# A change to a kernel

A Trainium2 kernel in raw Bass. Each change is traced through the code before it is run; then its result is given, and at the end why.

## The inputs

From the reference program:

~~~python
kernel_name = 'mk_pixart_seq_d4_seqx_r8_2205f4'
~~~

The reference program's inputs, by name, type and shape:

~~~text
x: float32 [32, 128, 128]
cond_1024: float32 [32, 128]
ctx_1024: float32 [32, 77, 128]
mask_BxS2_bf1: bool [32, 77]
mask_SxS_bk0: bool [128, 128]
L0_xcond_adaLN_W: float32 [128, 1152]
L0_xcond_adaLN_b: float32 [1152]
L0_xcond_norm1_w: float32 [128]
L0_xcond_qkv_W: float32 [128, 384]
L0_xcond_attn_out_W: float32 [128, 128]
L0_xcond_normc_w: float32 [128]
L0_xcond_cq_W: float32 [128, 128]
L0_xcond_ck_W: float32 [128, 128]
L0_xcond_cv_W: float32 [128, 128]
L0_xcond_co_W: float32 [128, 128]
L0_xcond_norm2_w: float32 [128]
L0_xcond_mlp_W1: float32 [128, 512]
L0_xcond_mlp_b1: float32 [512]
L0_xcond_mlp_W2: float32 [512, 128]
L0_xcond_mlp_b2: float32 [128]
L1_xcond_ln_gamma: float32 [128]
L1_xcond_ln_beta: float32 [128]
L1_xcond_Wq: float32 [128, 128]
L1_xcond_Wk: float32 [128, 128]
L1_xcond_Wv: float32 [128, 128]
L1_xcond_router_W: float32 [384, 3]
L1_xcond_router_b: float32 [3]
L1_xcond_e_w1: float32 [3, 384, 256]
L1_xcond_e_b1: float32 [3, 256]
L1_xcond_e_w2: float32 [3, 256, 128]
L1_xcond_e_b2: float32 [3, 128]
L1_xcond_gate_w1: float32 [384, 128]
L1_xcond_gate_b1: float32 [128]
L1_xcond_gate_w2: float32 [128, 128]
L1_xcond_gate_b2: float32 [128]
L1_xcond_out_w: float32 [128, 128]
L1_xcond_out_b: float32 [128]
L2_xcond_Wq: float32 [128, 128]
L2_xcond_bq: float32 [128]
L2_xcond_Wkv: float32 [128, 256]
L2_xcond_bkv: float32 [256]
L2_xcond_Wp: float32 [128, 128]
L2_xcond_bp: float32 [128]
L2_xcond_Wss_q: float32 [128, 256]
L2_xcond_bss_q: float32 [256]
L2_xcond_Wss_kv: float32 [128, 256]
L2_xcond_bss_kv: float32 [256]
L3_xcond_ln1_g: float32 [128]
L3_xcond_ln1_b: float32 [128]
L3_xcond_aff1_w: float32 [128, 256]
L3_xcond_aff1_b: float32 [256]
L3_xcond_ln2_g: float32 [128]
L3_xcond_ln2_b: float32 [128]
L3_xcond_aff2_w: float32 [128, 256]
L3_xcond_aff2_b: float32 [256]
L3_xcond_sa_qw: float32 [128, 128]
L3_xcond_sa_qb: float32 [128]
L3_xcond_sa_kw: float32 [128, 128]
L3_xcond_sa_kb: float32 [128]
L3_xcond_sa_vw: float32 [128, 128]
L3_xcond_sa_vb: float32 [128]
L3_xcond_sa_ow: float32 [128, 128]
L3_xcond_sa_ob: float32 [128]
L3_xcond_ca_qw: float32 [128, 128]
L3_xcond_ca_qb: float32 [128]
L3_xcond_ca_kw: float32 [128, 128]
L3_xcond_ca_kb: float32 [128]
L3_xcond_ca_vw: float32 [128, 128]
L3_xcond_ca_vb: float32 [128]
L3_xcond_ca_ow: float32 [128, 128]
L3_xcond_ca_ob: float32 [128]
L3_xcond_ffn_w1: float32 [128, 512]
L3_xcond_ffn_b1: float32 [512]
L3_xcond_ffn_w2: float32 [512, 128]
L3_xcond_ffn_b2: float32 [128]
~~~

## The kernel

This version passes the check below. Parts that the changes do not touch are left out, as marked.

~~~python
from contextlib import ExitStack
import numpy as np
import concourse.bass as bass
from concourse import mybir
F32 = mybir.dt.float32
F32R = mybir.dt.float32r
BF16 = mybir.dt.bfloat16
U8 = mybir.dt.uint8
U32 = mybir.dt.uint32
ALU = mybir.AluOpType
ACT = mybir.ActivationFunctionType
AX_X = mybir.AxisListType.X
B, S, D = 32, 128, 128
NH, HD = 16, 8
NG, NJ, TILE = 4, 4, 32
SK = 77
NE, RH, DFF = 3, 256, 512
EPS = 1e-5
HEAD_SCALE = float(HD) ** -0.5
L1_SCALE = float(D) ** -0.5
MASKED = -(2.0 ** 96)
QUAD = 4
PACKS = [
# ... lines 24 to 35 left out
    ("w_l3", [("l3_aff1", 2 * D), ("l3_aff1_b", 2), ("l3_aff2", 2 * D), ("l3_aff2_b", 2),
# ... lines 37 to 39 left out
              ("l3_w1", DFF), ("l3_b1", 4), ("l3_w2", 4 * D)]),
]
ROWS = ["l0_b2", "l2_ob", "l3s_ob", "l3c_ob", "l3_b2", "l1_ob", "l1_gb2", "l1_router_b"]
EARLY, LATE = ("w_ada", "w_l0", "w_mlp"), ("w_l2", "w_l3")
PACK_COLS = {p: sum(n for _, n in items) for p, items in PACKS}
NB = B // QUAD
NQ = 5 * NB
WAYS = 8
# ... lines 48 to 54 stand in the diff
    def wait_ge(self, sem, value):
        if value > self.met.get(id(sem), 0):
            self.engine.wait_ge(sem, value)
            self.met[id(sem)] = value
class Layer:
    def __init__(self, name, first, nk, mask):
        self.name, self.first, self.nk, self.mask = name, first, nk, mask
        self.rope = name == "l0"
        self.gated = name in ("l0", "l0c")
        self.wq, self.wk, self.wv, self.wo = (f"{name}_{s}" for s in "qkvo")
LAYERS = [Layer("l0", 0, S, "qk"), Layer("l0c", NB, SK, "kv"),
# ... lines 66 to 70 left out
        self.index, self.k, self.slot, self.kind, self.q, self.c = index, k, slot, kind, q, q % NB
# ... lines 72 to 76 left out
    for phase, (lo, hi) in enumerate(PHASES):
# ... lines 78 to 87 left out
    for i, (_, slot, kind, q) in enumerate(found):
# ... lines 89 to 92 left out
NORMS = norms()
NORM_OF = {(it.kind, it.q): it for it in NORMS}
# ... lines 95 to 106 left out
def expert_uses():
    uses = []
    for c in range(NC + 1):
        now, last = c < NC, c >= 1
        hidden = [("hid", c, k) for k in range(7)] if now else []
        uses += hidden[0:2]
        if last:
            uses += [("gate", c - 1, 0)]
        uses += hidden[2:4]
        if last:
            uses += [("mix", c - 1, 0)]
        uses += hidden[4:7]
# ... lines 119 to 133 stand in the diff
            return ctx.enter_context(nc.sbuf_tensor(name, shape, dt))
        def psum(name, shape):
            return ctx.enter_context(nc.psum_tensor(name, shape, F32))
        def sem(name):
            return ctx.enter_context(nc.semaphore(name))
        gates_hbm = nc.dram_tensor("gates_hbm", (3, B, D), F32, kind="Internal").ap()
        x = sb("x", [S, B, D])
        ctxT = sb("ctxT", [D, B, SK])
        normT = sb("normT", [D, B, S])
        packs = {p: sb("pack_" + p, [128, PACK_COLS[p]]) for p in ("const", "cond", "w_l1")}
        layers_w = sb("layers_w", [128, max(sum(PACK_COLS[p] for p in group) for group in (EARLY, LATE))])
        for group in (EARLY, LATE):
            at = 0
# ... lines 147 to 149 left out
        W = {}
        for p, items in PACKS:
            at = 0
# ... lines 153 to 158 left out
        R = {name: rows_bc[:, k, :] for k, name in enumerate(ROWS)}
# ... lines 160 to 177 left out
        g_bc = [shared[:, B * SK // 2 + i * QUAD * D:B * SK // 2 + (i + 1) * QUAD * D] for i in range(2)]
        xkn = [shared[:, i * QUAD * SK:(i + 1) * QUAD * SK] for i in range(3)]
        ctx_tok = [shared[:, 3 * QUAD * SK + i * QUAD * D:3 * QUAD * SK + (i + 1) * QUAD * D] for i in range(3)]
# ... lines 181 to 183 left out
        mv = [[sb(f"mv{f}{i}", [128, QUAD, 2]) for i in range(2)] for f in range(2)]
        logv = [sb(f"logv{f}", [128, QUAD]) for f in range(2)]
        rst = [[sb(f"rst{f}{i}", [128, QUAD]) for i in range(2)] for f in range(2)]
        xh = [sb(f"xh{f}", [128, QUAD, D]) for f in range(2)]
        hat = sb("hat", [128, QUAD * S])
        gated = [sb(f"gated{i}", [128, QUAD * D]) for i in range(2)]
# ... lines 190 to 193 left out
        VCOLS = QUAD * NH * TILE
# ... lines 195 to 204 left out
        scores = psum("scores", [128, NG, 512])
        row_scores = psum("row_scores", [128, 2, 512])
        turn_bank, av_bank = psum("turns", [128, 512]), psum("weighed", [128, 512])
        banks = [scores[:, j, :] for j in range(NG)] + [row_scores[:, j, :] for j in range(2)] + [turn_bank[:, :], av_bank[:, :]]
        nat_cols, attn_cols, max_cols = slice(0, 2 * S), slice(2 * S, 3 * S), slice(3 * S, 3 * S + S // 2)
        ld = {key: sem("ld_" + key) for key in ["mask_qk", "mask_kv", "ctx", "neg_row", "rows", "gate_rows"]
              + [p_ for p_, _ in PACKS] + [f"x{c}" for c in range(NB)]
              + [f"g{i}" for i in range(2)] + [f"ctx_tok{i}" for i in range(3)]}
        pack_of = {name: p_ for p_, items in PACKS for name, _ in items}
        stored, gates_stored = sem("stored"), sem("gates_stored")
        def L(name):
# ... lines 216 to 222 stand in the diff
        qr_done, v_done, qblk_done, kblk_r_done = sem("qr_done"), sem("v_done"), sem("qblk_done"), sem("kblk_r_done")
        rows_in, rows_done, max_done = sem("rows_in"), sem("rows_done"), sem("max_done")
        hi_done, lo_done, negm_turned, nblk_done = sem("hi_done"), sem("lo_done"), sem("negm_turned"), sem("nblk_done")
        scores_done, shifted, exp_done, av_done = sem("scores_done"), sem("shifted"), sem("exp_done"), sem("av_done")
        pair_done, nat_done, rden_done, attn_done = sem("pair_done"), sem("nat_done"), sem("rden_done"), sem("attn_done")
        attn_turned, attnT_done, wo_done, wo_read = sem("attn_turned"), sem("attnT_done"), sem("wo_done"), sem("wo_read")
        x_gated, x_biased, ffn_biased = sem("x_gated"), sem("x_biased"), sem("ffn_biased")
        mlp_in, mlp_act, mlp_out, mlp_read, mlp_delta, mlp_added = (
            sem("mlp_" + s) for s in ("in", "act", "out", "read", "delta", "added"))
        anchors_in, anchors_mm, anchors_done = sem("anchors_in"), sem("anchors_mm"), sem("anchors_done")
        a_stats, a_aggr, a_var, a_rstd, a_xhat, a_back, a_nx = (
            sem("a_" + s) for s in ("stats", "aggr", "var", "rstd", "xhat", "back", "nx"))
        a_proj, a_qkv, a_scores, a_max, a_exp, a_rden, a_pn, a_pturned, a_pT, a_ev_mm, a_ev = (
            sem("a_" + s) for s in ("proj", "qkv", "scores", "max", "exp", "rden", "pn", "pturned", "pT", "ev_mm", "ev"))
        a_logits, a_logged, a_rmax, a_rexp, a_rr, a_probs = (
            sem("a_" + s) for s in ("logits", "logged", "rmax", "rexp", "rr", "probs"))
        sig_c_done, silu_c_done = sem("sig_c_done"), sem("silu_c_done")
        mod_mm, mod_done, fold_in, fold_mm, fold_done = (sem("mod_mm"), sem("mod_done"), sem("fold_in"), sem("fold_mm"),
# ... lines 241 to 244 left out
        ffn_in, ffn_act, ffn_out, ffn_x = sem("ffn_in"), sem("ffn_act"), sem("ffn_out"), sem("ffn_x")
        l2mod = {n: sb(n + "_mod", [128, 2, B]) for n in MODS}
        l2A = {n: sb(n + "A", [128, B]) for n in MODS}
        l3B = {n: sb(n + "B", [128, B]) for n in ("l3_1", "l3_2")}
        silu_c, sig_c = sb("silu_c", [128, B]), sb("sig_c", [128, B])
        def affine(it):
            seqs = slice(it.c * QUAD, (it.c + 1) * QUAD)
            if it.kind in ("l0", "l0c", "l0m"):
                i = ("l0", "l0c", "l0m").index(it.kind)
                return l0A[i][:, seqs], l0mod[:, 3 * i, seqs], dve_setup, DVE_AT[f"l0A{i}"]
            if it.kind in ("l2k", "l2"):
                n = {"l2k": "l2k", "l2": "l2q"}[it.kind]
                return l2A[n][:, seqs], l2mod[n][:, 1, seqs], mod_done, 2 * len(MODS)
            n = {"l3s": "l3_1", "l3f": "l3_2"}[it.kind]
            return l2A[n][:, seqs], l3B[n][:, seqs], mod_done, 2 * len(MODS)
        def quad(t, c):
            return t[:, c * QUAD:(c + 1) * QUAD, :].rearrange("p b s -> p (b s)")
        def norm_source(it, s):
# ... lines 263 to 268 stand in the diff
            return xkn[it.c % 3] if it.kind == "l2k" else xn[it.q % 3]
        def by_seq(t):
            return t.rearrange("p (b s) -> p b s", b=QUAD)
        def kv_source(q):
            layer, c = layer_of(q), q % NB
            if layer.name in ("l0c", "l3c"):
                return quad(ctxT, c)
            return xkn[c % 3] if layer.name == "l2" else xn[q % 3]
        def x_after(q):
            return (x_gated if layer_of(q).gated else wo_read), q + 1
        def x_before(q):
            if q < NB:
                return ld[f"x{q}"], 16
            return (e_added, NC) if layer_of(q).name == "l2" else x_after(q - NB)
        def norm_source_ready(it):
# ... lines 284 to 291 stand in the diff
            return (rope_done, 2 * q + 2) if layer_of(q).rope else (k_done, q - NB + 1)
        mq, lift_q, neg_f, live_rows = (p[0][:, i, :] for i in range(4))
        gates, gate_rows = p[1][0:B, 0:3, :], p[1][0:B, 3:6, :]
        USES = expert_uses()
        USE_AT = {u: k for k, u in enumerate(USES)}
        E_FREED = {"hid": lambda c, k: (e_hid, 7 * c + k + 1), "mix": lambda c, i: (e_in, 2 * c + i + 1),
                   "gate": lambda c, i: (e_gz, c + 1)}
        def expert_bank(what, c, k):
            return banks[USE_AT[what, c, k] % 6]
        def expert_bank_freed(what, c, k):
            at = USE_AT[what, c, k]
            if at < 6:
                return a_probs, B
            before, c0, k0 = USES[at - 6]
            return E_FREED[before](c0, k0)
        half = lambda t, i: t[:, PAIR * i:PAIR * (i + 1), :]
        flat = lambda t: t.rearrange("p a b -> p (a b)")
        four = lambda i, k: p[i][:, NJ * k:NJ * (k + 1), :]
        e_sigs = [[half(four(0, k), i) for k in range(2)] for i in range(2)]
        e_gate_h = [half(four(0, 2), i) for i in range(2)]
        e_gates = [half(four(0, 3), i) for i in range(2)]
        e_gzs = [half(four(1, 0), i) for i in range(2)]
        e_deltas = [half(four(1, 1), i) for i in range(2)]
        e_mix_in = [flat(four(1, 2 + i)[:, 0:NE, :]) for i in range(2)]
        e_mix = [[qblk[h][:, i * S:(i + 1) * S] for i in range(2)] for h in range(2)]
        e_mixed_out = [half(by_seq(hat[:, :]), i) for i in range(2)]
        e_h = [[work[:, k, i * PAIR * S:(i + 1) * PAIR * S] for k in range(2 * NE)] for i in range(2)]
        mlp_h = [[work[:, 4 * i + f, :] for f in range(4)] for i in range(2)]
        h_anchor, g_anchor, r_anchor = (sb("h_anchor", [128, 6, B]), sb("g_anchor", [128, 1, B]),
                                        sb("r_anchor", [128, NE, B]))
        b2_rows = sb("b2_rows", [128, NE * D])
        router_in, b2_in = p[0][:, 0, 0:NE * B], p[0][:, 1:1 + NE, :]
        fold_rows = [rot[0][:, k * D:(k + 1) * D] for k in range(len(FOLDS))]
        probs = sb("probs", [128, B, NE])
        a_buf = [four(w_ // 4, w_ % 4) for w_ in range(WAYS)]
# ... lines 327 to 340 stand in the diff
            w.wait_ge(ld["cond"], 16)
            for c in range(9):
                mm = e.matmul(turn_bank[:, c * B:(c + 1) * B], W["l0_ada"][:, c * 128:(c + 1) * 128], condT,
                              start=True, stop=True)
            mm.then_inc(pe_setup, 1)
            for i in range(3):
                at = (3 * i + 2) * D
                mm = e.matmul(row_scores[0:B, 0, i * D:(i + 1) * D], condT, W["l0_ada"][:, at:at + D], start=True, stop=True)
            mm.then_inc(pe_setup, 1)
            w.wait_ge(ld["const"], 16)
# ... lines 351 to 353 left out
            e.matmul(av_bank[:, S:2 * S], live_rows, ident, start=True, stop=True).then_inc(pe_setup, 1)
# ... lines 355 to 416 left out
            def rows(n, h):
# ... lines 418 to 431 left out
                for i in range(2):
                    at = slice(TILE * (2 * h + i), TILE * (2 * h + i + 1))
# ... lines 434 to 447 left out
            def exact(n):
# ... lines 449 to 454 left out
                for g in range(NG):
                    at = slice(TILE * g, TILE * (g + 1))
# ... lines 457 to 460 left out
            def shift(n):
# ... lines 462 to 464 left out
                for g in range(NG):
                    at = slice(TILE * g, TILE * (g + 1))
# ... lines 467 to 470 left out
            def weigh(n):
# ... lines 472 to 475 left out
                w.wait_ge(pair_done, n)
                for g in range(NG):
                    i2, i1 = divmod(g, 2)
                    for j in range(NJ):
                        at = q % 2 * VCOLS + (s * NH + g * NJ + j) * TILE + (0 if i1 else 16)
# ... lines 481 to 483 left out
                mm.then_inc(av_done, 1)
            def turn_pair(n):
                w.wait_ge(pair_done, n + 1)
# ... lines 487 to 490 left out
                mm.then_inc(nat_done, 1)
            def turn_attn(n):
                w.wait_ge(attn_done, n + 1)
# ... lines 494 to 499 stand in the diff
                def scores_read(t):
                    qi, cl = divmod(t, QUAD)
                    if cl == 0 and qi + 2 in quads:
# ... lines 503 to 508 left out
                    if t in norm_at:
                        w.wait_ge(ln_scaled, norm_at[t].index + 1)
                    if cl == 2 and qi - 2 in quads:
                        w.wait_ge(wo_read, qi - 1)
# ... lines 513 to 519 left out
                for t in range(4 * lo - 16, 4 * hi + TAIL):
# ... lines 521 to 542 left out
                    w.wait_ge(exp_done, max(min(2 * t + 1, 8 * hi), 8 * lo))
# ... lines 544 to 550 left out
                        project_v(qi + 1)
                    if cl == 3 and qi + 3 in quads:
                        project_q(qi + 3)
                    if t in norm_at:
# ... lines 555 to 560 stand in the diff
                w.wait_ge(max_done, 8 * q)
# ... lines 562 to 584 stand in the diff
            for c in range(6):
                mm = e.matmul(banks[0][:, c * B:(c + 1) * B],
                              W["l1_w1"][:, 2 * NE * RH + c * 128:2 * NE * RH + (c + 1) * 128], condT,
                              start=True, stop=True)
            mm.then_inc(anchors_mm, 1)
            e.matmul(banks[1][:, 0:B], W["l1_gw1"][:, 2 * D:3 * D], condT, start=True, stop=True).then_inc(anchors_mm, 1)
            w.wait_ge(anchors_in, NE)
            e.matmul(banks[2][:, 0:NE * B], W["ones"], router_in, start=True, stop=True).then_inc(anchors_mm, 1)
            for k in range(6):
                mm = e.matmul(banks[3 + k // 4][:, k % 4 * D:(k % 4 + 1) * D], W["l1_w2T"][:, k * D:(k + 1) * D], W["l1_ow"],
                              start=True, stop=True)
            mm.then_inc(anchors_mm, 1)
            w.wait_ge(anchors_in, 2 * NE)
# ... lines 598 to 642 left out
            for what, c, k in USES:
                i = c % 2
                bank = expert_bank(what, c, k)
                freed, value = expert_bank_freed(what, c, k)
                if what == "hid":
# ... lines 648 to 650 left out
                    for part, src in ((0, nx), (1, ev)):
                        at = part * NE * RH + (k - 1) * 128
                        weight = W["l1_w1"][:, at:at + 128] if k else W["l1_gw1"][:, part * D:(part + 1) * D]
                        mm = e.matmul(bank[:, 0:cols], weight, src, start=(part == 0), stop=(part == 1))
                elif what == "mix":
                    w.wait_ge(freed, value)
# ... lines 657 to 662 left out
                else:
                    w.wait_ge(freed, value)
# ... lines 665 to 668 left out
            w.wait_ge(e_hid, 7 * NC)
            w.wait_ge(e_in, 2 * NC)
            w.wait_ge(e_gz, NC)
# ... lines 672 to 679 stand in the diff
                f = it.family
                w.wait_ge(*norm_source_ready(it))
                w.wait_ge(ln_stats[f], it.k)
                for s in range(QUAD):
                    mm = e.bn_stats(bn[f][0:it.n, s, :], norm_source(it, s))
                mm.then_inc(ln_bn[f], 1)
                w.wait_ge(ln_bn[f], it.k + 1)
                w.wait_ge(ln_xhat, BEFORE2[it.index] + 1)
                for s in range(QUAD):
                    mm = e.bn_aggr(mv[f][it.k % 2][0:it.n, s, :], bn[f][0:it.n, s, :])
                mm.then_inc(ln_stats[f], 1)
            w.wait_ge(ld["const"], 16)
            e.tensor_copy(ident_bf[:, :], ident).then_inc(dve_setup, 1)
            e.tensor_copy(ones_bf[:, :], W["ones"]).then_inc(dve_setup, 1)
            e.tensor_copy(select[:, :, :], W["slot_rows"].unsqueeze(2).to_broadcast([128, QUAD, S])).then_inc(dve_setup, 1)
            w.wait_ge(pe_setup, PE_AT["l0mod"])
            e.tensor_tensor(l0mod[:, :, :], turn_bank[:, 0:9 * B].rearrange("p (c b) -> p c b", c=9),
                            W["l0_ada_b"][:, 0:9].unsqueeze(2).to_broadcast([128, 9, B]), ALU.add).then_inc(dve_setup, 1)
# ... lines 698 to 739 left out
            def scale_normed(it):
                scale, _, ready, value = affine(it)
# ... lines 742 to 752 left out
            def rotate(q, which):
                live = 0 if which == 0 else 1
                dst = (q_of, k_of)[which][q % 3]
                proj, freed = ((proj_q, (qblk_done, 4 * (q - 3) + 4)), (proj_k, (scores_done, 4 * (q - 3) + 4)))[which]
# ... lines 757 to 763 left out
            def take_q(q):
# ... lines 765 to 772 left out
                else:
                    bias = W[layer.name + "_qb"]
# ... lines 775 to 795 left out
            def normalise(n, quads):
# ... lines 797 to 805 left out
                e.tensor_tensor(attn[i][:, :, :], nat[:, :, 0:HD], rden[i][:, :].unsqueeze(2).to_broadcast([128, NH, HD]),
                                ALU.mult).then_inc(attn_done, 1)
            def take_attn(n):
                q, s = divmod(n, QUAD)
                w.wait_ge(attn_turned, n + 1)
                w.wait_ge(wo_done, q - 1)
                e.tensor_copy(attnT[q % 2][:, s * S:(s + 1) * S], turn_bank[:, attn_cols]).then_inc(attnT_done, 1)
            def residual(q):
# ... lines 814 to 826 stand in the diff
                for t in range(4 * lo - 16, 4 * hi + TAIL):
                    qi, cl = divmod(t, QUAD)
                    if t - 3 in jobs:
                        normalise(t - 3, quads)
                    if t - 4 in jobs:
                        take_attn(t - 4)
                    if t + 5 in jobs:
                        row_max(t + 5, 0)
                    for family in range(2):
                        if (t, family) in STATS_AT[phase]:
                            take_stats(STATS_AT[phase][t, family])
                    if cl == 3 and qi + 1 in quads:
                        spread_max(qi + 1)
                    if t + 5 in jobs:
                        row_max(t + 5, 1)
                    if cl == 0 and qi + 2 in quads and layer_of(qi + 2).rope:
                        rotate(qi + 2, 1)
                    if cl == 1 and qi + 3 in quads and layer_of(qi + 3).name == "l3c":
                        take_x(qi + 3)
                    if cl == 2 and qi - 2 in quads:
                        residual(qi - 2)
                    if cl == 2 and qi + 1 in quads:
                        split_max(qi + 1)
                    if cl == 3 and qi + 3 in quads:
                        if layer_of(qi + 3).rope:
                            rotate(qi + 3, 0)
                        else:
# ... lines 854 to 871 stand in the diff
            for k in range(NE):
                e.tensor_scalar(router_in[:, k * B:(k + 1) * B], condT, W["l1_router"][:, 2 * NE + k:2 * NE + k + 1], None,
                                ALU.mult).then_inc(anchors_in, 1)
            for k in range(NE):
                e.tensor_scalar(b2_in[:, k, :], W["ones"], W["l1_b2"][:, k:k + 1], None, ALU.mult).then_inc(anchors_in, 1)
            w.wait_ge(anchors_mm, 2)
            e.tensor_tensor(g_anchor[:, 0, :], banks[1][:, 0:B], W["l1_gb1"].to_broadcast([128, B]),
                            ALU.add).then_inc(anchors_done, 1)
            w.wait_ge(anchors_mm, 3)
            e.tensor_tensor(r_anchor[:, :, :], banks[2][:, 0:NE * B].rearrange("p (r b) -> p r b", r=NE),
                            R["l1_router_b"][:, 0:NE].unsqueeze(2).to_broadcast([128, NE, B]), ALU.add).then_inc(anchors_done, 1)
            w.wait_ge(anchors_mm, 4)
            e.tensor_copy(W["l1_w2T"][:, 0:4 * D], banks[3]).then_inc(anchors_done, 1)
            e.tensor_copy(W["l1_w2T"][:, 4 * D:6 * D], banks[4][:, 0:2 * D]).then_inc(anchors_done, 1)
            w.wait_ge(anchors_mm, 5)
            e.tensor_tensor(b2_rows[:, :].rearrange("p (r d) -> p r d", r=NE),
                            banks[5][:, 0:NE * D].rearrange("p (r d) -> p r d", r=NE),
                            R["l1_ob"].unsqueeze(1).to_broadcast([128, NE, D]), ALU.add).then_inc(anchors_done, 1)
# ... lines 890 to 959 left out
            def expert_hidden(c, k):
# ... lines 961 to 968 left out
                for h in range(PAIR):
                    b = c * PAIR + h
                    done = e.scalar_tensor_tensor(dst[:, h * S:(h + 1) * S], bank[:, h * S:(h + 1) * S],
# ... lines 972 to 978 left out
            def expert_mix(c, h):
# ... lines 980 to 985 left out
                at = 2 * (2 * c + h)
                e.tensor_scalar(e_mix[h][0], e_mix_in[i][:, 0:D], probs[:, b, 0:1], None, ALU.mult).then_inc(e_step, 1)
                w.wait_ge(e_step, at + 1)
                e.scalar_tensor_tensor(e_mix[h][1], e_mix_in[i][:, D:2 * D], probs[:, b, 1:2], e_mix[h][0],
                                       ALU.mult, ALU.add).then_inc(e_step, 1)
                w.wait_ge(e_step, at + 2)
                w.wait_ge(e_delta, c - 1)
                e.scalar_tensor_tensor(e_mixed_out[i][:, h, :], e_mix_in[i][:, 2 * D:3 * D], probs[:, b, 2:3], e_mix[h][1],
                                       ALU.mult, ALU.add).then_inc(e_mixed, 1)
            for c in range(NC + 1):
# ... lines 996 to 1001 left out
                if c < NC:
                    for k in range(4, 7):
                        expert_hidden(c, k)
# ... lines 1005 to 1014 stand in the diff
            def root(it):
                f, i = it.family, it.k % 2
                w.wait_ge(ln_stats[f], it.k + 1)
                w.wait_ge(ln_rstd[f], it.k)
                w.wait_ge(pool_setup, 1)
                e.activation(logv[f][0:it.n, :], mv[f][i][0:it.n, :, 1], ACT.Ln, bias=eps_col[0:it.n, 0:1]).then_inc(ln_log[f], 1)
                w.wait_ge(ln_log[f], it.k + 1)
                w.wait_ge(ln_xhat, BEFORE2[it.index] + 1)
                e.activation(rst[f][i][0:it.n, :], logv[f][0:it.n, :], ACT.Exp, scale=-0.5).then_inc(ln_rstd[f], 1)
# ... lines 1024 to 1028 left out
            def take_k(q):
# ... lines 1030 to 1034 left out
                if layer.mask == "kv":
                    done = e.copy(k_of[q % 3][:, 0:cols], scores[:, 0, 0:cols])
                else:
                    done = e.activation(k_of[q % 3][:, 0:cols], scores[:, 0, 0:cols], ACT.Identity,
                                        bias=W[layer.name + "_kb"])
                done.then_inc(k_done, 1)
            def take_v(q):
                nk = layer_of(q).nk
                at = q % 2 * VCOLS + 16
# ... lines 1044 to 1048 left out
            def exponentiate(n, h):
# ... lines 1050 to 1052 left out
                w.wait_ge(av_done, n - 1)
                w.wait_ge(gates_stored, 16)
                e.activation(p[n % 2][0:nk, 8 * h:8 * h + 8, :],
                             scores[0:nk, 2 * h:2 * h + 2, :].rearrange("p g (j q) -> p (g j) q", j=NJ), ACT.Exp,
                             bias=hide, scale=HEAD_SCALE).then_inc(exp_done, 1)
            def take_pair(n):
                w.wait_ge(av_done, n + 1)
                w.wait_ge(nat_done, n - 1)
                e.copy(pair[n % 2][:, :, :], av_bank[:, 0:2 * S].rearrange("p (c s) -> p c s", c=2)).then_inc(pair_done, 1)
            def attention(phase):
                lo, hi = PHASES[phase]
                jobs, quads, norm_at = range(4 * lo, 4 * hi), range(lo, hi), NORM_AT[phase]
                for t in range(4 * lo - 16, 4 * hi + TAIL):
# ... lines 1066 to 1071 stand in the diff
                            exponentiate(t, h)
                    if cl == 0 and qi + 2 in quads and not layer_of(qi + 2).rope:
                        take_k(qi + 2)
                    if cl == 2 and qi + 1 in quads:
                        take_v(qi + 1)
                    if t - 1 in jobs:
                        take_pair(t - 1)
                    it = norm_at.get(t + 4)
                    if it and not it.family:
# ... lines 1081 to 1094 stand in the diff
                for b, k, ps, t in ways:
                    w.wait_ge(a_aggr, b + 1)
                    e.activation(a_small["a_lnv"][k][:, :], a_small["a_mv"][k][:, 1:2], ACT.Ln,
                                 bias=eps_col[:, 0:1]).then_inc(a_var, 1)
# ... lines 1099 to 1102 left out
                for b, k, ps, t in ways:
                    w.wait_ge(a_back, b + 1)
                    e.activation(normT[:, b, :], ps[:, 0:S], ACT.Identity, bias=W["l1_beta"],
# ... lines 1106 to 1113 left out
                for b, k, ps, t in ways:
                    w.wait_ge(a_rmax, b + 1)
                    e.activation(a_small["a_re"][k][:, :], a_small["a_lg"][k][:, :], ACT.Exp,
                                 bias=a_small["a_rm"][k][:, 0:1],
                                 accum_out=a_small["a_rsum"][k][:, :]).then_inc(a_rexp, 1)
            e.activation(sig_c[:, :], condT, ACT.Sigmoid).then_inc(sig_c_done, 1)
            def expert_sigmoid(c, k):
# ... lines 1121 to 1124 left out
                for h in range(PAIR):
                    b = c * PAIR + h
                    done = e.activation(e_sigs[i][k % 2][:, h, :], bank[:, h * S:(h + 1) * S], ACT.Sigmoid,
                                        bias=anchor[:, chunk, b:b + 1])
                done.then_inc(e_sig, 1)
# ... lines 1130 to 1137 left out
                    e.activation(e_gates[(c - 1) % 2], e_gzs[(c - 1) % 2], ACT.Sigmoid).then_inc(e_gate, 1)
                if c < NC:
                    for k in range(4, 7):
                        expert_sigmoid(c, k)
# ... lines 1142 to 1149 stand in the diff
                e.memset(v[:, :], 0.0).then_inc(pool_zeroed, 1)
            def place_ones(times):
                w.wait_ge(pool_zeroed, times)
                e.memset(v[:, 16:16 + 2 * VCOLS].rearrange("p (h c) -> p h c", c=TILE)[:, :, HD:HD + 1],
# ... lines 1154 to 1157 left out
            w.wait_ge(ld["const"], 16)
            def spread_q(n):
                q, s = divmod(n, QUAD)
                ready, value = q_ready(q)
                w.wait_ge(ready, value)
                w.wait_ge(scores_done, n - 1)
                e.tensor_tensor(qblk[n % 2][:, :].rearrange("p (j s) -> p j s", j=NJ),
                                q_of[q % 3][:, s * S:(s + 1) * S].unsqueeze(1).to_broadcast([128, NJ, S]),
                                W["own_head"].unsqueeze(2).to_broadcast([128, NJ, S]), ALU.mult).then_inc(qblk_done, 1)
            def spread_k(n):
# ... lines 1168 to 1172 left out
                e.tensor_tensor(kblk_r[n % 2][:, 0:NJ * nk].rearrange("p (j k) -> p j k", j=NJ),
                                k_of[q % 3][:, s * nk:(s + 1) * nk].unsqueeze(1).to_broadcast([128, NJ, nk]),
                                W["own_head"].unsqueeze(2).to_broadcast([128, NJ, nk]), ALU.mult).then_inc(kblk_r_done, 1)
            def add_rotated(q, which):
                dst = (q_of, k_of)[which][q % 3]
                w.wait_ge(rope_half, 4 * q + 2 * which + 2)
                e.tensor_tensor(dst, dst, rot[which][:, :], ALU.add).then_inc(rope_done, 1)
            def normalise_x(it):
# ... lines 1181 to 1190 stand in the diff
                w.wait_ge(ln_scaled, it.index + 1)
                if it.kind in ("l2k", "l2", "l0", "l0c", "l3s"):
                    w.wait_ge(proj_v, it.q - 2)
                    w.wait_ge(proj_q, it.q - 2)
                    w.wait_ge(proj_k, it.q - 2)
                e.tensor_tensor(by_seq(norm_target(it)), by_seq(hat[:, 0:it.cols]),
                                shift.unsqueeze(2).to_broadcast([128, QUAD, it.n]), ALU.add).then_inc(ln_done, 1)
            def add_rows(c, row, done):
                xs = x[:, c * QUAD:(c + 1) * QUAD, :]
                e.tensor_tensor(xs, xs, R[row].unsqueeze(1).to_broadcast([128, QUAD, D]), ALU.add).then_inc(done, 1)
            def add_gated(q):
                w.wait_ge(wo_read, q + 1)
                w.wait_ge(ln_xhat, NORM_OF[layer_of(q).name, q].index + 1)
                xs = quad(x, q % NB)
                e.tensor_tensor(xs, xs, gated[q % 2][:, :], ALU.add).then_inc(x_gated, 1)
            def attention(phase):
                lo, hi = PHASES[phase]
                jobs, quads, norm_at = range(4 * lo, 4 * hi), range(lo, hi), NORM_AT[phase]
                for t in range(4 * lo - 16, 4 * hi + TAIL):
                    qi, cl = divmod(t, QUAD)
                    if t + 1 in jobs:
                        spread_q(t + 1)
                    if t + 6 in jobs:
                        spread_k(t + 6)
                    if cl == 0 and qi + 2 in quads and layer_of(qi + 2).rope:
                        add_rotated(qi + 2, 0)
                    if cl == 1 and qi + 2 in quads and layer_of(qi + 2).rope:
                        add_rotated(qi + 2, 1)
                    if t - 1 in norm_at:
                        shift_normed(norm_at[t - 1])
                    if t + 1 in norm_at:
                        normalise_x(norm_at[t + 1])
                        if norm_at[t + 1].kind == "l3f":
                            w.wait_ge(ln_xhat, norm_at[t + 1].index + 1)
                            add_rows(norm_at[t + 1].c, "l3_b2", ffn_biased)
                    if cl == 1 and qi in quads and not layer_of(qi).gated:
                        layer = layer_of(qi)
                        w.wait_ge(fold_done, len(FOLDS))
                        if layer.name == "l3c":
                            w.wait_ge(raw_turned, qi % NB + 1)
                        else:
                            w.wait_ge(ln_xhat, NORM_OF[layer.name, qi].index + 1)
# ... lines 1233 to 1243 stand in the diff
                w.wait_ge(e_gate, c + 1)
                e.tensor_tensor(e_deltas[c % 2], e_mixed_out[c % 2], e_gates[c % 2], ALU.mult).then_inc(e_delta, 1)
                w.wait_ge(e_delta, c + 1)
                e.tensor_tensor(xs, xs, e_deltas[c % 2], ALU.add).then_inc(e_added, 1)
# ... lines 1248 to 1250 left out
            attention(1)
        def sync_program(e):
            w = Waits(e)
            e.dma_start(packs["const"][:, :], a["const"]).then_inc(ld["const"], 16)
            e.dma_start(x[:, 0:QUAD, :], a["x_tok"][:, 0:QUAD, :]).then_inc(ld["x0"], 16)
            e.dma_start(packs["cond"][:, :], a["cond"]).then_inc(ld["cond"], 16)
            e.dma_start(packs["w_ada"], a["w_ada"]).then_inc(ld["w_ada"], 16)
            e.dma_start(mask_qk[:, :], a["mask_qk"]).then_inc(ld["mask_qk"], 16)
            e.dma_start(mask_kv[:, :], a["mask_kv"]).then_inc(ld["mask_kv"], 16)
            e.dma_start(gate_rows, a["gate_rows"].unsqueeze(0).to_broadcast([B, 3, D])).then_inc(ld["gate_rows"], 16)
            for c in range(1, NB):
                seqs = slice(c * QUAD, (c + 1) * QUAD)
                e.dma_start(x[:, seqs, :], a["x_tok"][:, seqs, :]).then_inc(ld[f"x{c}"], 16)
                if c == 1:
                    e.dma_start(packs["w_l0"], a["w_l0"]).then_inc(ld["w_l0"], 16)
            e.dma_start(ctxT[:, :, :], a["ctxT"]).then_inc(ld["ctx"], 16)
# ... lines 1267 to 1269 left out
            for g in range(NG):
                e.dma_start(neg_row[TILE * g:TILE * g + 1, :, :], neg_bk_bf[:, :]).then_inc(ld["neg_row"], 16)
            e.dma_start(packs["w_mlp"], a["w_mlp"]).then_inc(ld["w_mlp"], 16)
# ... lines 1273 to 1284 stand in the diff
            for name in LATE:
                e.dma_start(packs[name], a[name]).then_inc(ld[name], 16)
            for c in range(NB):
                if c >= 3:
                    w.wait_ge(ln_xhat, NORM_OF["l2k", 2 * NB + c - 3].index + 1)
                seqs = slice(c * QUAD, (c + 1) * QUAD)
                e.dma_start(by_seq(ctx_tok[c % 3][0:SK, :]), a["ctx_tok"][:, seqs, :]).then_inc(ld[f"ctx_tok{c % 3}"], 16)
            for c in range(NB):
                seqs = slice(c * QUAD, (c + 1) * QUAD)
                w.wait_ge(ffn_x, c + 1)
# ... lines 1295 to 1298 left out
        def _(e):
            tensor_program(e)
        @block.vector
        def _(e):
            vector_program(e)
        @block.scalar
        def _(e):
            scalar_program(e)
        @block.gpsimd
        def _(e):
            pool_program(e)
        @block.sync
        def _(e):
# ... lines 1312 to 1336 left out
def kernel(**inputs):
# ... lines 1338 to 1359 left out
    w1 = z("L1", "e_w1").transpose(1, 0, 2).reshape(3 * D, NE * RH)
# ... lines 1361 to 1400 left out
~~~

## The check

Each version is built for the chip and then run in the instruction-level simulator with its race detector on. The run must end, and the outputs must be finite and agree with the reference within bounds. A version can fail by a data race, a semaphore race, a deadlock, NaN or inf, wrong values, a read of memory that it has not written, or a refusal by the build. The simulator fills memory that was never written with NaN and refuses most reads of bytes that still belong to an earlier tile. The race detector takes semaphore waits and drains, with what follows from them, as order. Queue order serves between TensorE's matmuls and transposes, except in the row-tile case below; on another engine it does not order a compute instruction's write after an earlier compute instruction's read, whatever the distance. It also counts as data races, when nothing orders them, two engines on one PSUM bank and 32-partition quadrant, reads included; two matmuls from different row tiles of one tiling mode into one bank and quadrant; and two Pool instructions in which different Q7 cores both read or both write the same 16 partitions, the cores being counted from each operand's start partition. A wait on an engine's compute instruction covers its earlier compute instructions. Most reads of SBUF or PSUM bytes last written under another tensor's name are refused, padding included.

## Change 1, to the kernel above

~~~diff
--- before.py
+++ after.py
@@ -48,7 +48,7 @@
 PAIR = 2
 NC = B // PAIR
 PHASES = [(0, 2 * NB), (2 * NB, NQ)]
-TAIL = 13
+TAIL = 2 * NB + 2
 class Waits:
     def __init__(self, engine):
         self.engine, self.met = engine, {}
@@ -119,15 +119,12 @@
         if last:
             uses += [("mix", c - 1, 1)]
     return uses
-def mlp_uses():
-    uses = [(0, f) for f in range(4)]
-    for c in range(NB):
-        if c + 1 < NB:
-            uses += [(c + 1, f) for f in range(4)]
-        uses.append((c, 4))
-    return uses
-MLP_USES = mlp_uses()
-MLP_AT = {u: k for k, u in enumerate(MLP_USES)}
+def gate_uses():
+    uses = [(4 * (q + 2) + 2, q // NB, q % NB) for q in range(2 * NB)]
+    uses += [(8 * NB + 2 * c + 3, 2, c) for c in range(NB)]
+    return sorted(uses)
+GATE_USES = gate_uses()
+GATE_AT = {(g, c): k for k, (_, g, c) in enumerate(GATE_USES)}
 def build(nc, a, out_x):
     with ExitStack() as ctx:
         def sb(name, shape, dt=F32):
@@ -216,7 +213,7 @@
             return ld[pack_of[name]]
         dve_setup, pe_setup, pool_setup, pool_zeroed = sem("dve_setup"), sem("pe_setup"), sem("pool_setup"), sem("pool_zeroed")
         ln_bn, ln_stats, ln_log, ln_rstd = ([sem(f"{s}{f}") for f in range(2)] for s in ("ln_bn", "ln_stats", "ln_log", "ln_rstd"))
-        ln_xhat, ln_turned, ln_scaled, ln_done = sem("ln_xhat"), sem("ln_turned"), sem("ln_scaled"), sem("ln_done")
+        ln_centred, ln_xhat, ln_turned, ln_scaled, ln_done = sem("ln_centred"), sem("ln_xhat"), sem("ln_turned"), sem("ln_scaled"), sem("ln_done")
         raw_turned, raw_done = sem("raw_turned"), sem("raw_done")
         proj_q, proj_k, proj_v = sem("proj_q"), sem("proj_k"), sem("proj_v")
         rope_half, rope_done, q_done, k_done = sem("rope_half"), sem("rope_done"), sem("q_done"), sem("k_done")
@@ -263,6 +260,8 @@
             if it.kind == "l2k":
                 return ctx_tok[it.c % 3][0:SK, s * D:(s + 1) * D]
             return x[:, it.c * QUAD + s, :]
+        def norm_sources(it):
+            return by_seq(ctx_tok[it.c % 3][0:SK, :]) if it.kind == "l2k" else x[:, it.c * QUAD:(it.c + 1) * QUAD, :]
         def norm_target(it):
             if it.kind in ("l0m", "l3f"):
                 return quad(normT, it.c)
@@ -284,8 +283,19 @@
             if it.kind == "l2k":
                 return ld[f"ctx_tok{it.c % 3}"], 16 * (it.c // 3 + 1)
             return x_after(it.q) if it.family else x_before(it.q)
-        def gate_ready(k):
-            return ld[f"g{k % 2}"], 16 * (k // 2 + 1)
+        def gate_ready(g, c):
+            return ld[f"g{GATE_AT[g, c] % 2}"], 16 * (GATE_AT[g, c] // 2 + 1)
+        def gate_of(g, c):
+            return g_bc[GATE_AT[g, c] % 2]
+        def gate_used(k):
+            _, g, c = GATE_USES[k]
+            return (mlp_delta, c + 1) if g == 2 else (wo_read, g * NB + c + 1)
+        def first_layer_at(t, hi):
+            c, rest = divmod(t - 4 * hi, 2)
+            return c if rest == 0 and 0 <= c < NB else None
+        def second_layer_at(t, hi):
+            c, rest = divmod(t - 4 * hi - 3, 2)
+            return c if rest == 0 and 0 <= c < NB else None
         def q_ready(q):
             return (rope_done, 2 * q + 1) if layer_of(q).rope else (q_done, q - NB + 1)
         def k_ready(q):
@@ -327,14 +337,8 @@
         a_small = {name: [sb(f"{name}{w}", [128, n]) for w in range(WAYS)] for name, n in (
             ("a_stat", 6), ("a_mv", 2), ("a_lnv", 1), ("a_rst", 1), ("a_m", 1), ("a_den", 1), ("a_rd", 1),
             ("a_lg", NE), ("a_rm", 1), ("a_re", NE), ("a_rsum", 1), ("a_rrr", 1))}
-        def mlp_bank(c, f):
-            return banks[MLP_AT[c, f] % 8]
-        def mlp_bank_freed(c, f, act_done, freed):
-            at = MLP_AT[c, f]
-            if at < 8:
-                return act_done, 0
-            c0, f0 = MLP_USES[at - 8]
-            return (act_done, 4 * c0 + f0 + 1) if f0 < 4 else (freed, c0 + 1)
+        mlp_banks, mlp_out_bank = [scores[:, 2, :], scores[:, 3, :], row_scores[:, 0, :], row_scores[:, 1, :]], av_bank[:, :]
+        mlp_t = [flat(four(i, 0)) for i in range(2)]
         def tensor_program(e):
             w = Waits(e)
             w.wait_ge(ld["w_ada"], 16)
@@ -494,6 +498,26 @@
                 w.wait_ge(attnT_done, n)
                 e.transpose(turn_bank[:, attn_cols], attn[n % 2][:, :, :].rearrange("p h d -> p (h d)"),
                             ident).then_inc(attn_turned, 1)
+            def first_layer(phase, c, hi):
+                weight, in_done, act_done = (("l0_w1", mlp_in, mlp_act), ("l3_w1", ffn_in, ffn_act))[phase]
+                w.wait_ge(L(weight), 16)
+                w.wait_ge(max_done, 8 * hi)
+                w.wait_ge(exp_done, 8 * hi)
+                w.wait_ge(ln_done, NORM_OF[("l0m", "l3f")[phase], hi - NB + c].index + 1)
+                for f in range(4):
+                    w.wait_ge(act_done, 4 * (c - 1) + f + 1)
+                    e.matmul(mlp_banks[f], W[weight][:, f * 128:(f + 1) * 128], quad(normT, c), start=True,
+                             stop=True).then_inc(in_done, 1)
+            def second_layer(phase, c, hi):
+                weight, act_done, out_done, freed = (("l0_w2", mlp_act, mlp_out, mlp_read), ("l3_w2", ffn_act, ffn_out, ffn_x))[phase]
+                w.wait_ge(pair_done, 4 * hi)
+                w.wait_ge(freed, c)
+                w.wait_ge(act_done, 4 * c + 4)
+                for s in range(QUAD):
+                    for k in range(4):
+                        mm = e.matmul(mlp_out_bank[:, s * D:(s + 1) * D], mlp_h[c % 2][k][:, s * S:(s + 1) * S],
+                                      W[weight][:, k * D:(k + 1) * D], start=(k == 0), stop=(k == 3))
+                mm.then_inc(out_done, 1)
             def attention(phase):
                 lo, hi = PHASES[phase]
                 jobs, quads, norm_at = range(4 * lo, 4 * hi), range(lo, hi), NORM_AT[phase]
@@ -555,6 +579,10 @@
                         turn_normed(norm_at[t])
                     if t - 1 in jobs:
                         weigh(t - 1)
+                    if first_layer_at(t, hi) is not None:
+                        first_layer(phase, first_layer_at(t, hi), hi)
+                    if second_layer_at(t, hi) is not None:
+                        second_layer(phase, second_layer_at(t, hi), hi)
             def banks_after_attention(phase):
                 q = PHASES[phase][1]
                 w.wait_ge(exp_done, 8 * q)
@@ -562,23 +590,8 @@
                 w.wait_ge(attnT_done, 4 * q)
                 w.wait_ge(ln_done, A_NORMS if phase == 0 else len(NORMS))
                 w.wait_ge(wo_read, q)
-            def mlp(w1, w2, in_done, act_done, out_done, freed):
-                w.wait_ge(L(w1), 16)
-                for c, f in MLP_USES:
-                    w.wait_ge(*mlp_bank_freed(c, f, act_done, freed))
-                    if f < 4:
-                        e.matmul(mlp_bank(c, f), W[w1][:, f * 128:(f + 1) * 128], quad(normT, c), start=True,
-                                 stop=True).then_inc(in_done, 1)
-                        continue
-                    w.wait_ge(act_done, 4 * c + 4)
-                    for s in range(QUAD):
-                        for k in range(4):
-                            mm = e.matmul(mlp_bank(c, 4)[:, s * D:(s + 1) * D], mlp_h[c % 2][k][:, s * S:(s + 1) * S],
-                                          W[w2][:, k * D:(k + 1) * D], start=(k == 0), stop=(k == 3))
-                    mm.then_inc(out_done, 1)
             attention(0)
             banks_after_attention(0)
-            mlp("l0_w1", "l0_w2", mlp_in, mlp_act, mlp_out, mlp_read)
             w.wait_ge(mlp_act, 4 * NB)
             w.wait_ge(mlp_read, NB)
             w.wait_ge(L("l1_q"), 16)
@@ -672,8 +685,6 @@
             w.wait_ge(fold_done, len(FOLDS))
             w.wait_ge(e_added, NC)
             attention(1)
-            banks_after_attention(1)
-            mlp("l3_w1", "l3_w2", ffn_in, ffn_act, ffn_out, ffn_x)
         def vector_program(e):
             w = Waits(e)
             def take_stats(it):
@@ -814,13 +825,28 @@
                 layer, c = layer_of(q), q % NB
                 w.wait_ge(wo_done, q + 1)
                 if layer.gated:
-                    w.wait_ge(*gate_ready(q))
+                    w.wait_ge(*gate_ready(q // NB, c))
                     w.wait_ge(x_gated, q - 1)
-                    done = e.tensor_tensor(gated[q % 2][:, :], scores[:, 1, :], g_bc[q % 2], ALU.mult)
+                    done = e.tensor_tensor(gated[q % 2][:, :], scores[:, 1, :], gate_of(q // NB, c), ALU.mult)
                 else:
                     w.wait_ge(x_biased, q - 2 * NB + 1)
                     done = e.tensor_tensor(quad(x, c), scores[:, 1, :], quad(x, c), ALU.add)
                 done.then_inc(wo_read, 1)
+            def gated_perceptron(c, hi):
+                t = mlp_t[c % 2]
+                w.wait_ge(mlp_out, c + 1)
+                w.wait_ge(av_done, 4 * hi)
+                w.wait_ge(mlp_added, c - 1)
+                w.wait_ge(ld["rows"], 16)
+                e.tensor_tensor(by_seq(t), by_seq(mlp_out_bank), R["l0_b2"].unsqueeze(1).to_broadcast([128, QUAD, D]),
+                                ALU.add).then_inc(mlp_read, 1)
+                w.wait_ge(mlp_read, c + 1)
+                w.wait_ge(*gate_ready(2, c))
+                e.tensor_tensor(t, t, gate_of(2, c), ALU.mult).then_inc(mlp_delta, 1)
+            def perceptron(c):
+                w.wait_ge(ffn_out, c + 1)
+                w.wait_ge(ffn_biased, c + 1)
+                e.tensor_tensor(quad(x, c), mlp_out_bank, quad(x, c), ALU.add).then_inc(ffn_x, 1)
             def attention(phase):
                 lo, hi = PHASES[phase]
                 jobs, quads, norm_at = range(4 * lo, 4 * hi), range(lo, hi), NORM_AT[phase]
@@ -854,18 +880,12 @@
                             take_q(qi + 3)
                     if t in norm_at:
                         scale_normed(norm_at[t])
+                    c = second_layer_at(t, hi)
+                    if c is not None and phase == 0:
+                        gated_perceptron(c, hi)
+                    elif c is not None:
+                        perceptron(c)
             attention(0)
-            for c in range(NB):
-                t = gated[c % 2]
-                w.wait_ge(mlp_out, c + 1)
-                w.wait_ge(x_gated, 2 * NB)
-                w.wait_ge(mlp_added, c - 1)
-                w.wait_ge(ld["rows"], 16)
-                e.tensor_tensor(by_seq(t[:, :]), by_seq(mlp_bank(c, 4)), R["l0_b2"].unsqueeze(1).to_broadcast([128, QUAD, D]),
-                                ALU.add).then_inc(mlp_read, 1)
-                w.wait_ge(mlp_read, c + 1)
-                w.wait_ge(*gate_ready(2 * NB + c))
-                e.tensor_tensor(t[:, :], t[:, :], g_bc[c % 2], ALU.mult).then_inc(mlp_delta, 1)
             w.wait_ge(anchors_mm, 1)
             e.tensor_tensor(h_anchor[:, :, :], banks[0][:, 0:6 * B].rearrange("p (c b) -> p c b", c=6),
                             W["l1_b1"][:, 0:6].unsqueeze(2).to_broadcast([128, 6, B]), ALU.add).then_inc(anchors_done, 1)
@@ -1005,10 +1025,6 @@
                 if c >= 1:
                     expert_mix(c - 1, 1)
             attention(1)
-            for c in range(NB):
-                w.wait_ge(ffn_out, c + 1)
-                w.wait_ge(ffn_biased, c + 1)
-                e.tensor_tensor(quad(x, c), mlp_bank(c, 4), quad(x, c), ALU.add).then_inc(ffn_x, 1)
         def scalar_program(e):
             w = Waits(e)
             e.preload_act_table_set("natural_log_exp_and_others")
@@ -1066,6 +1082,8 @@
                     qi, cl = divmod(t, QUAD)
                     it = norm_at.get(t + 1)
                     if it and it.family:
+                        if t > 4 * hi:
+                            e.preload_act_table_set("natural_log_exp_and_others")
                         root(it)
                     for h in range(2):
                         if t in jobs:
@@ -1081,14 +1099,17 @@
                         root(it)
                     if cl == 1 and qi + 2 in quads:
                         round_q(qi + 2)
-            def mlp_hidden(c, func, bias, in_done, out_done, act_done):
+                    if first_layer_at(t, hi) is not None:
+                        mlp_hidden(phase, first_layer_at(t, hi), hi)
+            def mlp_hidden(phase, c, hi):
+                func, bias, in_done, out_done, act_done = (
+                    (ACT.Gelu_apprx_tanh, "l0_b1", mlp_in, mlp_out, mlp_act), (ACT.Gelu, "l3_b1", ffn_in, ffn_out, ffn_act))[phase]
+                w.wait_ge(scores_done, 4 * hi)
                 for f in range(4):
                     w.wait_ge(in_done, 4 * c + f + 1)
                     w.wait_ge(out_done, c - 1)
-                    e.activation(mlp_h[c % 2][f], mlp_bank(c, f), func, bias=W[bias][:, f:f + 1]).then_inc(act_done, 1)
+                    e.activation(mlp_h[c % 2][f], mlp_banks[f], func, bias=W[bias][:, f:f + 1]).then_inc(act_done, 1)
             attention(0)
-            for c in range(NB):
-                mlp_hidden(c, ACT.Gelu_apprx_tanh, "l0_b1", mlp_in, mlp_out, mlp_act)
             e.preload_act_table_set("natural_log_exp_and_others")
             for v0 in range(0, B, WAYS):
                 ways = [(b, b - v0, banks[b - v0], a_buf[b - v0]) for b in range(v0, v0 + WAYS)]
@@ -1142,8 +1163,6 @@
             e.preload_act_table_set("natural_log_exp_and_others")
             w.wait_ge(e_added, NC)
             attention(1)
-            for c in range(NB):
-                mlp_hidden(c, ACT.Gelu, "l3_b1", ffn_in, ffn_out, ffn_act)
         def pool_program(e):
             w = Waits(e)
             def prepare_values():
@@ -1181,10 +1200,12 @@
                 f, i = it.family, it.k % 2
                 w.wait_ge(ln_rstd[f], it.k + 1)
                 w.wait_ge(ln_turned, BEFORE[it.index] + 1)
-                for s in range(QUAD):
-                    done = e.tensor_scalar(xh[f][0:it.n, s, :], norm_source(it, s), mv[f][i][0:it.n, s, 0:1],
-                                           rst[f][i][0:it.n, s:s + 1], ALU.subtract, ALU.mult)
-                done.then_inc(ln_xhat, 1)
+                hat_x = xh[f][0:it.n, :, :]
+                e.tensor_tensor(hat_x, norm_sources(it), mv[f][i][0:it.n, :, 0:1].to_broadcast([it.n, QUAD, D]),
+                                ALU.subtract).then_inc(ln_centred, 1)
+                w.wait_ge(ln_centred, it.index + 1)
+                e.tensor_tensor(hat_x, hat_x, rst[f][i][0:it.n, :].unsqueeze(2).to_broadcast([it.n, QUAD, D]),
+                                ALU.mult).then_inc(ln_xhat, 1)
             def shift_normed(it):
                 _, shift, ready, value = affine(it)
                 w.wait_ge(ready, value)
@@ -1233,11 +1254,13 @@
                         add_rows(qi % NB, layer.name + "_ob", x_biased)
                     if cl == 3 and qi - 2 in quads and layer_of(qi - 2).gated:
                         add_gated(qi - 2)
-            attention(0)
-            for c in range(NB):
+                    if phase == 0 and second_layer_at(t, hi) is not None:
+                        add_perceptron(second_layer_at(t, hi))
+            def add_perceptron(c):
                 w.wait_ge(mlp_delta, c + 1)
                 xs = quad(x, c)
-                e.tensor_tensor(xs, xs, gated[c % 2][:, :], ALU.add).then_inc(mlp_added, 1)
+                e.tensor_tensor(xs, xs, mlp_t[c % 2], ALU.add).then_inc(mlp_added, 1)
+            attention(0)
             for c in range(NC):
                 xs = x[:, c * PAIR:(c + 1) * PAIR, :]
                 w.wait_ge(e_mixed, 2 * c + 2)
@@ -1273,12 +1296,9 @@
             e.dma_start(rows_bc[:, :, :], a["rows"].unsqueeze(0).to_broadcast([128, len(ROWS), D])).then_inc(ld["rows"], 16)
             e.dma_start(packs["w_l1"][:, :], a["w_l1"]).then_inc(ld["w_l1"], 16)
             w.wait_ge(gates_stored, 16)
-            for k in range(3 * NB):
-                g, c = divmod(k, NB)
-                if 2 <= k < 2 * NB + 2:
-                    w.wait_ge(wo_read, k - 1)
-                elif k >= 2 * NB + 2:
-                    w.wait_ge(mlp_delta, k - 2 * NB - 1)
+            for k, (_, g, c) in enumerate(GATE_USES):
+                if k >= 2:
+                    w.wait_ge(*gate_used(k - 2))
                 e.dma_start(by_seq(g_bc[k % 2]), gates_hbm[g, c * QUAD:(c + 1) * QUAD, :].unsqueeze(0).to_broadcast(
                     [128, QUAD, D])).then_inc(ld[f"g{k % 2}"], 16)
             w.wait_ge(mlp_delta, NB)
~~~

### Trace

1. Hunks in order.
- `TAIL` 13 -> 18 (NB=8).
- `mlp_uses` goes, `gate_uses` comes.
- New semaphore `ln_centred`.
- `norm_sources` added.
- Gate helpers and `first_layer_at`/`second_layer_at` added.
- MLP banks fixed: scores 2 and 3, row_scores 0 and 1, output in `av_bank`. `mlp_t[i] = flat(four(i, 0))`, in `p[i]`.
- Tensor: `first_layer`/`second_layer` run inside attention; `mlp` and the second `banks_after_attention` go.
- Vector: `residual` takes its gate by use order; `gated_perceptron`, `perceptron` join the loop; both tail loops go, with their wait `x_gated >= 2 * NB`.
- Scalar: `mlp_hidden` joins the loop, with a table preload.
- Pool: `normalise_x` becomes two tensor_tensor; `add_perceptron` joins the loop.
- Sync: gate DMAs follow `GATE_USES`.

2. Loop range. `range(4 * lo - 16, 4 * hi + TAIL)` in phase 0 (hi=16) ends at t=81. First layers fall at t=64, 66, ..., 78; second layers at 67, 69, ..., 81. All eight of each are issued. Phase 1 (hi=40) ends at 177, and its last second layer is at 160+3+14=177. The range suffices.

3. Does the gate order match consumption? Attention uses sit at 4(q+2)+2: q=14 at 66, q=15 at 70. Perceptron uses sit at 67, 69, 71, ..., 81. Entries: k=14 (1,6), k=15 (2,0), k=16 (2,1), k=17 (1,7), k=18 (2,2), k=23 (2,7). Vector runs residual(15) at t=70, between perceptrons 1 and 2, in the same order. Slots: k=17 uses slot 1 after `gate_used(15)`, mlp_delta >= 1; k=18 uses slot 0 after mlp_delta >= 2; k=19 uses slot 1 after wo_read >= 16. The load waits are 16*(k//2+1); k=17 needs 144 on g1. Each DMA follows the consumer of its slot's previous load, which itself waited for the full count. Slot reuse and counts agree.

4. Can the interleaving deadlock? First layer c needs l0m norm c. residual(8+c) is at t=42+4c and add_gated at 43+4c, so c=7 is added at 71. The passing code ended its loop at t=76, and Pool shifts at norm time + 1, so every shift is at t <= 76, before tensor reaches first_layer(7) at 78. Scalar at t=64 waits `mlp_in`, supplied by tensor at t=64. Tensor at 67 waits `mlp_act` 4, supplied by scalar at 64. Vector at 67 waits `mlp_out` 1. Pool at 67 waits `mlp_delta` 1. First layer 2 waits `mlp_act` 4(c-1)+f+1, which the previous scalar call supplies. No cycle appears among the printed lines.

5. PSUM. The first layer waits `max_done` 8*hi and `exp_done` 8*hi, covering row_scores and score banks 2 and 3 after their attention reads. The second layer waits `pair_done` 4*hi before writing `av_bank`, then `freed, c`, meaning vector has read output c-1. The residual projection is read from scores bank 1, a different bank. The turn bank is separate as well. The projection banks' lines are partly left out, so their indices are not judged.

6. Pool normalisation. The subtraction writes `xh[f]`, increments `ln_centred`, and the multiplication waits for `it.index + 1`; indices follow Pool order. The operands are in SBUF with the same start partition, and the broadcast shapes [n,4,128] match. The Trainium skill's GPSIMD page bars only PSUM, so this placement is legal. The arithmetic is the same subtract and multiply.

7. The new home of `mlp_t`. Four heads of 128 columns are 512 = QUAD*D columns. The first writer is `gated_perceptron`, after `w.wait_ge(av_done, 4 * hi)`: all weigh reads of `p` are finished, and the exponentials precede them. For reuse inside the loop, trip c=2 writes `mlp_t[0]` after mlp_added >= 1, so Pool's add(0) is done. Trip 7 writes `mlp_t[1]` after mlp_added >= 6, covering add(5). Inside the loop the two-deep rotation holds.

8. Who touches these bytes next? `mlp_t[0]` is `p[0][:, 0:4, :]`. The anchors use `router_in = p[0][:, 0, 0:NE * B]` and `b2_in = p[0][:, 1:1 + NE, :]`, which together lie inside the same four rows. Previously the perceptron's temporary was `gated[c % 2]`, so these did not overlap. Vector now writes `router_in` soon after attention(0). Is Pool's last read of `mlp_t[0]`, add_perceptron(6), ordered before that?

9. Vector's waits on the way. The highest mlp_added wait in `gated_perceptron` is c-1=6 at c=7. It covers adds 0 to 5, not add 6. Vector then waits `anchors_mm` 1, computes `h_anchor`, and issues `e.tensor_scalar(router_in[:, k * B:(k + 1) * B], ...)`. The tensor chain behind `anchors_mm` waits `banks_after_attention(0)`, `mlp_act` 32, `mlp_read` 8 and `L("l1_q")`. `mlp_read` 8 comes from vector itself, and none of these depends on `mlp_added` 7. In `banks_after_attention`, `ln_done` comes from Pool's shift at t <= 76, before add(6) at t=79. Gate load k=23 waits `gate_used(21)`, mlp_delta 6, again from vector. Scalar's `mlp_act` waits only `mlp_out`. No path leads from add(6)'s completion to the `router_in` write.

10. Check of the opposite direction: Pool's add(6) waits only `mlp_delta` 7. After that increment, vector can go on through trip 7 and the anchors while Pool still reads `mlp_t[0]`. On typical timing add(6) might finish first, but between Pool and Vector the detector takes only waits and drains, with what follows from them, as order. The read of `p[0]` columns 0 to 95 by Pool and the write by vector are therefore an unordered write after read. The same gap covers the `b2_in` writes, for which the printed waits add nothing from Pool.

11. Remaining places. `mlp_t[1]` is `p[1][:, 0:4, :]`, read last by add(7). It is reused later as `a_buf[4]`; that part is left out. `add_perceptron` writes x quad c after mlp_delta c+1, which follows `mlp_out` and the norm's `ln_done`, so earlier statistics reads are ordered. In phase 1, `perceptron` waits `ffn_biased`. The final output still waits `ffn_x`.

12. Weighing. Everything met earlier closes as far as the printed lines go. The missing order between Pool's add_perceptron(6) read and the vector anchor writes holds on every schedule, since no semaphore connects them. Values would probably be right in simulated time; the race detector should speak first. The forecast is a data race on `p[0]`.

Verdict before the run: it fails with a data race (chance of passing: 6 in 100).

### Result

The version failed with a data race.

~~~text
RaceCondition: Single-core race (core 0)
WRITE(p0) without proper synchronization with prior op READ(p0) which is Pool instruction #247, but this WRITE is only synchronized with Pool instructions through #246.
Prior Instruction I-17667 :  PL TensorTensor wait:S[mlp_delta]>=7 out=[dt.float32@x_set+3072:[[4096, 128], [1, 512]]] in=[dt.float32@x_set+3072:[[4096, 128], [1, 512]], dt.float32@p0_set:[[2048, 128], [1, 512]]] op=AluOpType.add  update:S[mlp_added]++1
Current Instruction I-10946 : DVE TensorScalarPtr out=[dt.float32@p0_set:[[2048, 128], [1, 32]]] in=[dt.float32@pack_cond_set:[[32, 128], [1, 32]], dt.float32@pack_w_l1_set+392:[[4117, 128], [1, 1]]] op0=AluOpType.mult reverse0=False op1=AluOpType.bypass reverse1=False apply_transpose=False is_tensor_scalar_addr=False is_scalar_tensor_tensor=False is_tensor_tensor_scan=False negate_second_output=False  update:S[anchors_in]++1
~~~

## Trying a fix

Steps 8 to 10 found it: Pool #247 waits `mlp_delta` 7 and reads `p0`; x offset 3072 is 6*QUAD*D, so it is add 6. The DVE `router_in` write, I-10946, reaches #246 only. Vector must wait `mlp_added` NB, which also covers add 7 on `p[1]`.

~~~diff
--- before.py
+++ after.py
@@ -890,4 +890,5 @@
             e.tensor_tensor(h_anchor[:, :, :], banks[0][:, 0:6 * B].rearrange("p (c b) -> p c b", c=6),
                             W["l1_b1"][:, 0:6].unsqueeze(2).to_broadcast([128, 6, B]), ALU.add).then_inc(anchors_done, 1)
+            w.wait_ge(mlp_added, NB)
             for k in range(NE):
                 e.tensor_scalar(router_in[:, k * B:(k + 1) * B], condT, W["l1_router"][:, 2 * NE + k:2 * NE + k + 1], None,
~~~

The wait puts all eight Pool adds before the `router_in` and `b2_in` writes, and before later work that follows Vector into `p[1]`. Pool's adds need only `mlp_delta`, which Vector has already raised to 8, so no cycle arises. The count NB equals the eight increments. What remains is a hidden fault in left-out lines or in phase 1, where the run had not yet arrived. Chance of passing: 80 in 100.

The patched version passed the check.

The run confirms that the added wait clears the reported race and builds no deadlock; the patched version was not run on a chip. It cures the fault and keeps the change's loops. "Vector must wait `mlp_added` NB" is too strong for `router_in`: 7 covers add 6. The eighth count also orders add 7, so the anchor writes give up overlap with that add. No run shows that `p[1]` needed it.

## Why change 1 failed

The deciding rule is in the check's text: the detector takes semaphore waits and drains, with what follows from them, as order. In the passing kernel the anchor lines were the same, but the temporary was `gated[c % 2]`, a buffer separate from `router_in` and `b2_in`.

A chip is exposed too: the Trainium skill's architecture overview calls unsynchronised concurrent access to the same memory a real hazard. Whether late timing would corrupt `x` there is not run.

The trace in hindsight. The forecast was right, by the true cause. Steps 8 to 10 decided it.

Two statements are false in their words, neither affecting the result. Step 9, "Scalar's `mlp_act` waits only `mlp_out`": `mlp_hidden` also waits `scores_done` 4·hi and `in_done` 4c+f+1. Step 6, the page "bars only PSUM": it also reports that 64-bit integer adds are rejected; these operands are F32.

Step 4 leaned on left-out norm placement, and the patched version's pass settles that for the checker. Step 11 left the `a_buf[4]` reuse open. The patched version passes there, but its wait also covers add 7. Step 12's "Values would probably be right" is a guess, not run.

To carry over. When a temporary moves into a shared buffer, list every other alias of those bytes. The rotation's own waits leave its last trips open, so look for an order, by one wait or through a chain of them, that puts the final readers before the next alias is written.
